# A change to a kernel

A Trainium2 kernel in raw Bass. Each change is traced through the code before it is run; then its result is given, and at the end why.

## The inputs

From the reference program:

~~~python
kernel_name = 'mk_seq_postln_d1_jaxref_r8_03d467'
~~~

The reference program's inputs, by name, type and shape:

~~~text
L0_attn_x: float32 [1, 2048, 128]
L0_attn_W_in: float32 [784, 128]
L0_attn_dt_W: float32 [16, 16]
L0_attn_dt_b: float32 [16]
L0_attn_A_log: float32 [16]
L0_attn_D_param: float32 [16]
L0_attn_W_out: float32 [128, 128]
L0_attn_norm_w: float32 [128]
L0_ffn_keys: float32 [16, 128]
L0_ffn_w1: float32 [16, 512, 128]
L0_ffn_b1: float32 [16, 512]
L0_ffn_w2: float32 [16, 128, 512]
L0_ffn_b2: float32 [16, 128]
L0_ffn_rw: float32 [16, 128]
L0_ffn_rb: float32 [16]
~~~

## The kernel

This version passes the check below. Parts that the changes do not touch are left out, as marked.

~~~python
from contextlib import ExitStack
import numpy as np
import concourse.bass as bass
from concourse import mybir
ALU = mybir.AluOpType
ACT = mybir.ActivationFunctionType
AX_X = mybir.AxisListType.X
F32 = mybir.dt.float32
BF16 = mybir.dt.bfloat16
I32 = mybir.dt.int32
U32 = mybir.dt.uint32
P = 128
D = 128
S = 2048
NT = S // P
H, HD, NS = 16, 8, 16
Q = 64
NC = P // Q
HH = H // 2
HQ = H // 4
# ... lines 21 to 28 stand in the diff
ROW = D + 3 * TOPK
RA, RI, RG = D, D + TOPK, D + 2 * TOPK
SKIP = float(4 * S * TOPK)
EPS_LN, EPS_RMS = 1e-5, 1e-6
class Step:
    def __init__(self, base, unroll, off, peeled):
        self.base, self.unroll, self.off, self.peeled = base, unroll, off, peeled
    def back(self, k):
        return Step(self.base, self.unroll, self.off - k, self.peeled)
    def val(self, mul=1, add=0):
        fixed = self.off * mul + add
        return fixed if self.peeled else self.base * (self.unroll * mul) + fixed
    def count(self):
        return self.val(1, 1)
    def slot(self, ring):
        return self.off % ring
# ... lines 45 to 50 stand in the diff
        return not self.peeled or self.off >= k
def run_steps(eng, body, n, unroll, lo, last, top=None):
    hi = lo + (n - lo) // unroll * unroll
    for s in range(lo):
        if top and s % unroll == 0:
            top(Step(0, unroll, s, True))
        body(Step(0, unroll, s, True))
    with eng.Fori(lo // unroll, hi // unroll) as i:
        if top:
            top(Step(i, unroll, 0, False))
        for u in range(unroll):
            body(Step(i, unroll, u, False))
    for s in range(hi, last):
        if top and s % unroll == 0:
            top(Step(0, unroll, s, True))
        body(Step(0, unroll, s, True))
# ... lines 67 to 71 left out
def const_table():
    p = np.arange(P)[:, None]
    cols = {}
    cols["ident"] = np.eye(P)
    same = (p // Q) == (np.arange(P)[None] // Q)
    cols["decay"] = same * ((p <= np.arange(P)[None]) * 1.0 - 0.5)
    cols["chunk0"] = np.repeat((p < Q) * 1.0, P, 1)
    cols["chunk1"] = np.repeat((p >= Q) * 1.0, P, 1)
    cols["before"] = (p < np.arange(P)[None]) * 1.0
    cols["ones"] = np.ones((P, P))
    cols["causal"] = (p % Q <= np.arange(Q)[None]) * 1.0
    cols["head4"] = (p % Q // NS == np.arange(HQ)[None]) * 1.0
    cols["head16"] = (p // NS == np.arange(H)[None] % HH) * 1.0
    cols["eids"] = np.tile(np.arange(E), (P, TOPK)) * 1.0
# ... lines 86 to 93 stand in the diff
        at[k] = (n, n + v.shape[1])
        n += v.shape[1]
        out.append(v.astype(np.float32))
    return at, np.ascontiguousarray(np.concatenate(out, 1))
SMALL = {"dt_b": (0, 16), "A_log": (16, 32), "D_param": (32, 48), "rb": (48, 64), "norm_w": (64, 65)}
def block_and_moe(nc, d, debug=None):
    at, _ = const_table()
    with ExitStack() as ctx:
        def sb(name, shape, dt=F32):
            return ctx.enter_context(nc.sbuf_tensor(name, shape, dt))
# ... lines 104 to 110 left out
        xT_all = sb("xT_all", [D, S])
# ... lines 112 to 115 left out
        kT = sb("kT", [D, 2, E])
        kw = sb("kw", [D, E])
        ksq = sb("ksq", [D, E])
        kb = sb("kb", [P, E])
        w1s = sb("w1s", [D, E, WB])
        w2s = sb("w2s", [P, E, FB, D])
# ... lines 122 to 124 left out
        def view(*shape):
            n = int(np.prod(shape))
            a = shared[:, used[0]:used[0] + n]
            used[0] += n
            if len(shape) > 1:
                names = " ".join("abcd"[:len(shape)])
                a = a.rearrange(f"p ({names}) -> p {names}", **dict(zip("abcd", shape)))
            return a
# ... lines 133 to 135 left out
        dtu, dta, dte, dtl, dts, dA = (view(NT * H) for n in range(6))
# ... lines 137 to 140 left out
        ts, gs, gx = view(NT, NC, H), view(NT * NC, H), view(NT * NC, H)
        gm = sb("gm", [P, NT * NC, H])
        before = sb("before", [P, P], BF16)
# ... lines 144 to 150 left out
        cb = [view(4, P), view(4, P)]
        cbd = [view(2, NC, HQ * Q) for i in range(2)]
        sc = [view(H, Q) for i in range(2)]
# ... lines 154 to 160 left out
        rows = two("rows", [P, ROW])
# ... lines 162 to 165 left out
        lg = two("lg", [P, E])
        v8, i8 = two("v8", [P, 8]), two("i8", [P, 8], U32)
        nv, gsum, gr = two("nv", [P, 1]), two("gsum", [P, 1]), two("gr", [P, 1])
        ge = two("ge", [P, TOPK])
        oh = two("oh", [P, TOPK, E])
        ohs = two("ohs", [P, TOPK, E])
# ... lines 172 to 181 stand in the diff
        tb = sb("tb", [P, 4, NBP])
        tbi = sb("tbi", [P, 2, NBP], I32)
        rowat = sb("rowat", [P, NBP])
        rp, g1, g2, pen = (sb(n, [P, NBP]) for n in ("rp", "g1", "g2", "pen"))
        warm = sb("warm", [P, 1])
        RB = 4
        used[0] = 0
# ... lines 189 to 194 stand in the diff
        idi = [sb(f"idi{i}", [P, 1], I32) for i in range(RB)]
        yb = [view(D), view(D)]
        yw = [view(D) for i in range(RB)]
        w1f, w2f = w1s[:].rearrange("p e f -> p (e f)"), w2s[:].rearrange("p e f d -> p (e f d)")
        def group_view(a, base, g, width):
            n = GT * width
            return a[:, base + g * n:base + (g + 1) * n].rearrange("p (t w) -> p t w", t=GT)
        y4 = [group_view(w1f, 0, g, TOPK * D) for g in range(NG)]
# ... lines 203 to 205 left out
        bank = [ctx.enter_context(nc.psum_tensor(f"bank{i}", [P, 512], F32)) for i in range(8)]
        xrows = nc.dram_tensor("xrows", (E * S, ROW), F32, kind="Internal").ap()
        yrows = nc.dram_tensor("yrows", (S * TOPK, D), F32, kind="Internal").ap()
        def c(name):
            return cst[:, at[name][0]:at[name][1]]
# ... lines 211 to 214 left out
        ld = {k: sem("ld_" + k) for k in "cst small dtlow xT0 xT1 xT2 xT3 win wout k x w1 w2 b2".split()}
# ... lines 216 to 225 left out
        sent = [sems(f"sent{k}", 2) for k in range(TOPK)]
        cnt_mm, c2, tb_mm, tab_done = (sem(n) for n in "cnt_mm c2 tb_mm tab_done".split())
        names3 = "bt_mm h_mm yb_mm bt_act w1_dve ht_act yb_dve yw_act c_id id_dve gt_dve"
        s3 = {n: sem(n) for n in names3.split()}
        got = sems("got", RB)
        put = sems("put", RB)
        names4 = "sum_fin c_fin sh_fin bn_fin ag_fin ve_fin pow_fin o_fin"
        sf = {n: sem(n) for n in names4.split()}
        y4in, oout = sems("y4in", NG), sem("oout")
        block = ctx.enter_context(nc.Block())
# ... lines 236 to 243 stand in the diff
        def _(sp):
            def load(k, dst, src):
                sp.dma_start(dst, src).then_inc(ld[k], 16)
            load("dtlow", dtlow[:], d["dtlow"])
            for g in range(4):
                load(f"xT{g}", xT_all[:, g * 4 * P:(g + 1) * 4 * P], d["xT"][:, g * 4 * P:(g + 1) * 4 * P])
            for k, dst in (("small", small), ("win", winT), ("cst", cst), ("k", kT), ("wout", woutT), ("x", x_all)):
                load(k, dst[:], d[{"win": "winT", "k": "kT", "wout": "woutT", "cst": "consts"}.get(k, k)])
            sp.wait_ge(zero_set, 1)
            sp.dma_start(xrows.rearrange("(e r) w -> r e w", e=E)[0:P, :, :],
                         zrow[:].unsqueeze(1).broadcast_to([P, E, ROW])).then_inc(zero_out, 16)
            sp.dma_start(w1s[:, :, 0:F + FB], d["w1T"]).then_inc(ld["w1"], 16)
            sp.dma_start(w1s[:, :, F + FB:WB], d["b2"].partition_broadcast(P).rearrange("p (e f) -> p e f", e=E)
                         ).then_inc(ld["b2"], 16)
            sp.dma_start(w2s[:], d["w2T"]).then_inc(ld["w2"], 16)
            sp.wait_ge(tab_done, 1)
            for k in range(TOPK):
                for j in range(2):
                    sp.wait_ge(sent[k][j], 16 * (NT // 2))
            def rows_in(s):
                b = s
                if not b.live(NBLK):
                    return
# ... lines 267 to 275 stand in the diff
                sp.dma_start(y4[g], yrows.rearrange("(g t p k) d -> g p t (k d)", g=NG, t=GT, k=TOPK)[g]
                             ).then_inc(y4in[g], 16)
        @block.tensor
        def _(pe):
            mm = pe.matmul
            pe.wait_ge(ld["dtlow"], 16)
            mm(bank[5][:, 0:H], dtlow[:, 0:D], dtlow[:, D:D + H], start=True, stop=True).then_inc(wc_mm, 1)
            pe.wait_ge(wc_cp, 1)
            for t in range(NT):
                if t % 4 == 0:
                    pe.wait_ge(ld[f"xT{t // 4}"], 16)
                m = mm(bank[6][:, t * H:(t + 1) * H], xT_all[:, t * P:(t + 1) * P], wdt[:, :], start=True, stop=True)
            m.then_inc(dtp_mm, 1)
            pe.wait_ge(wxd_done, 1)
            for t in range(NT):
                m = mm(bank[XD_BANKS[t // 4]][:, t % 4 * D:(t % 4 + 1) * D], xT_all[:, t * P:(t + 1) * P], wxd[:, :],
# ... lines 292 to 295 left out
            pe.wait_ge(ld["cst"], 16)
            mm(bank[7][:, 0:E], c("ones"), ksq[:, :], start=True, stop=True).then_inc(ksq_mm, 1)
            pe.wait_ge(s0v, 5)
            mm(bank[3][:, 0:NT * H], c("decay"), dA[:, :], start=True, stop=True)
            mm(bank[4][:, 0:256], c("chunk0"), dA[:, :], start=True, stop=True)
            mm(bank[4][:, 256:512], c("chunk1"), dA[:, :], start=True, stop=True).then_inc(dec_mm, 1)
            pe.wait_ge(xd_cp, 4)
            pe.wait_ge(kb_done, 1)
            for t in range(NT):
                m = mm(bank[Z_BANKS[t // 4]][:, t % 4 * D:(t % 4 + 1) * D], xT_all[:, t * P:(t + 1) * P],
# ... lines 306 to 308 left out
            def bank_of_z(t, n):
                if t.peeled and t.off == 0:
                    pe.wait_ge(sil_act, n)
            def project_cb(t):
                if t.had(1):
                    pe.wait_ge(s1["bd_act"], t.back(1).count())
                for k, c0 in enumerate((384, 512, 128, 256)):
                    m = mm(bank[2][:, k * P:(k + 1) * P], winT[:, c0:c0 + P], xT_all[:, bass.ds(t.val(P), P)],
# ... lines 317 to 324 left out
            def y_cross(t):
                b = t.slot(2)
                bank_of_z(t, 3)
                pe.wait_ge(s1["h_dve"], t.val(NC, 1))
# ... lines 329 to 331 left out
                for j in range(2):
                    for q in range(NC):
                        m = mm(bank[5][q * Q:(q + 1) * Q, j * 64:(j + 1) * 64], cb[b][:, j, q * Q:(q + 1) * Q],
                               hs[b][:, q, j, :], start=(j == 0), stop=False, skip_group_check=True)
                m.then_inc(s1["yc_mm"], 1)
            def y_intra(t, quarter):
                b = t.slot(2)
                for i in range(quarter * 4, quarter * 4 + 4):
# ... lines 340 to 342 left out
                    for q in range(NC):
                        r = slice(q * Q, (q + 1) * Q)
                        m = mm(bank[5][r, h * HD:(h + 1) * HD], sc[b][r, h, :], xz[b][r, q, h * HD:(h + 1) * HD],
                               start=False, stop=(i == H - 1), skip_group_check=True)
                if quarter == 3:
                    m.then_inc(s1["y_mm"], 1)
            def project(t):
# ... lines 350 to 354 left out
                mm(bank[b][:, 0:384], xT[b][:, :], winT[:, 0:384], start=True, stop=True).then_inc(s1["pj_mm"], 1)
            def tail_read(s):
                for done, t, mul, add in ((s1["res_dve"], s.back(4), 1, 1), (s1["lg_dve"], s.back(5), 1, 1),
                                          (s1["c_rb"], s.back(6), 5, 2)):
                    if t.live(NT):
                        pe.wait_ge(done, t.val(mul, add))
            def states(t):
# ... lines 362 to 365 left out
                if t.had(1):
                    pe.wait_ge(s1["c_st"], t.val(NC))
                for j in range(2):
                    m = mm(bank[7][:, j * P:(j + 1) * P], bs[b][:, j * P:(j + 1) * P],
                           xz[b][:, :, j * 64:(j + 1) * 64], start=True, stop=True)
                m.then_inc(s1["st_mm"], 1)
            def tail_free(s):
                if s.back(1).live(NT):
                    pe.wait_ge(s1["c_st"], s.back(1).val(NC, NC))
                else:
                    tail_read(s)
            def out_product(t):
                tail_free(t.back(-3))
                pe.wait_ge(s1["yt_act"], t.count())
                mm(bank[7][:, 256:384], yT[t.slot(2)][:, :], woutn[:, :], start=True, stop=True).then_inc(s1["wo_mm"], 1)
            def scores(t, j):
# ... lines 382 to 384 left out
                for q in range(NC):
                    for r in range(2):
                        half = slice(r * Q, (r + 1) * Q)
                        m = mm(bank[3 + r][q * Q:(q + 1) * Q, j * 256:(j + 1) * 256], cb[b][half, 2 + j, q * Q:(q + 1) * Q],
                               cbd[b][half, j, q, :], start=True, stop=True, skip_group_check=True)
# ... lines 390 to 398 left out
            def router(t):
                if t.peeled and not t.back(-1).live(NT):
                    tail_free(t.back(-4))
                pe.wait_ge(s1["x2t_act"], t.count())
                mm(bank[7][:, 384:384 + E], x2T[t.slot(2)][:, :], kw[:, :], start=True, stop=True).then_inc(s1["lg_mm"], 1)
            def positions(t):
                b = t.slot(2)
                if t.peeled and not t.back(-1).live(NT):
                    tail_free(t.back(-5))
                pe.wait_ge(s1["oh_dve"], t.count())
                if t.had(1):
                    pe.wait_ge(s1["c_rb"], t.back(1).val(5, 2))
                mm(bank[7][:, 400:400 + E], before[:, :], msk[b][:, :], start=True, stop=False)
                mm(bank[7][:, 400:400 + E], ones16[:, :], acc[b][:, :], start=False, stop=True).then_inc(s1["pos_mm"], 1)
# ... lines 413 to 415 left out
                         (lambda t: y_intra(t, 2), 2), (lambda t: scores(t, 1), 1), (x2_transpose, 4),
                         (lambda t: y_intra(t, 3), 2), (out_product, 3), (router, 4), (positions, 5))
                for fn, lag in order:
                    if s.back(lag).live(NT):
                        fn(s.back(lag))
            pe.wait_ge(ld["win"], 16)
            run_steps(pe, step, NT, 2, LO1, N1)
            pe.wait_ge(s1["c_rb"], (NT - 1) * 5 + 1)
            mm(bank[0][:, 0:E], ones16[:, :], acc[NT % 2][:, :], start=True, stop=True).then_inc(cnt_mm, 1)
            pe.wait_ge(c2, 18)
# ... lines 426 to 432 stand in the diff
            def hidden(b):
                u, w = b.slot(2), w1c[b.slot(RB)]
                pe.wait_ge(s3["bt_act"], b.count())
# ... lines 436 to 446 stand in the diff
                    pe.wait_ge(s3["yb_dve"], b.back(2).count())
                for f in range(FB):
                    m = mm(bank[5 + u][:, 0:D], hT[u][:, f * P:(f + 1) * P], w2s[:, bass.ds(ex, 1), f, :],
                           start=(f == 0), stop=(f == FB - 1))
                m.then_inc(s3["yb_mm"], 1)
            def step3(s):
                for fn, lag in ((rows_transpose, -1), (hidden, 0), (expert_out, 1)):
                    if s.back(lag).live(NBLK):
                        fn(s.back(lag))
            pe.wait_ge(tab_done, 1)
# ... lines 457 to 463 stand in the diff
            for g in range(NG):
                mm(bank[g][:, 0:GT * D].rearrange("p (t d) -> p t d", t=GT), ident,
                   x2_all[:, g * GT:(g + 1) * GT, :], start=True, stop=False)
            for g in range(NG):
                pe.wait_ge(y4in[g], 16)
                for k in (2, 3):
                    mm(bank[g][:, 0:GT * D].rearrange("p (t d) -> p t d", t=GT), ident,
                       y4[g][:, :, k * D:(k + 1) * D], start=False, stop=False)
                pe.wait_ge(sf["c_fin"], g + 1)
                mm(bank[g][:, 0:GT * D].rearrange("p (t d) -> p t d", t=GT), ident, s4[g],
                   start=False, stop=True).then_inc(sf["sum_fin"], 1)
        @block.vector
        def _(ve):
            tt, ts_, stt = ve.tensor_tensor, ve.tensor_scalar, ve.scalar_tensor_tensor
            ve.memset(zrow[:], 0.0).then_inc(zero_set, 1)
            for i in range(2):
# ... lines 480 to 485 stand in the diff
            ve.wait_ge(ld["small"], 16)
            ve.wait_ge(ld["win"], 16)
            tt(wxd[:].rearrange("p (h w) -> p h w", h=H), winT[:, 0:D].rearrange("p (h w) -> p h w", h=H),
               sm("D_param").unsqueeze(2).broadcast_to([P, H, HD]), ALU.mult).then_inc(wxd_done, 1)
            ve.wait_ge(ld["k"], 16)
            tt(ksq[:], kT[:, 0, :], kT[:, 0, :], ALU.mult).then_inc(ksq_done, 1)
            stt(out=kw[:], in0=kT[:, 0, :], scalar=2.0, in1=kT[:, 1, :], op0=ALU.mult, op1=ALU.add)
            ve.wait_ge(ld["cst"], 16)
            ve.tensor_copy(before[:], c("before"))
            ve.tensor_copy(ones16[:], c("ones")).then_inc(bf_done, 1)
            ve.wait_ge(ld["small"], 16)
# ... lines 497 to 499 left out
            def over_tiles(a):
                return a.unsqueeze(1).broadcast_to([P, NT, H])
            tt(v3(dtu), bank[6][:, 0:NT * H].rearrange("p (t h) -> p t h", t=NT), over_tiles(sm("dt_b")),
               ALU.add).then_inc(s0v, 1)
            ve.wait_ge(s0v, 1)
            stt(out=dta[:], in0=dtu[:], scalar=-1.0, in1=dtu[:], op0=ALU.mult, op1=ALU.min).then_inc(s0v, 1)
# ... lines 506 to 512 left out
            tt(kb[:], sm("rb"), bank[7][:, 0:E], ALU.subtract).then_inc(kb_done, 1)
            ve.wait_ge(ld["wout"], 16)
            ts_(woutn[:], woutT[:], sm("norm_w"), None, ALU.mult).then_inc(wo_done0, 1)
            ve.wait_ge(s0a, 3)
            stt(out=dts[:], in0=dtu[:], scalar=0.0, in1=dtl[:], op0=ALU.max, op1=ALU.add).then_inc(s0v, 1)
            ve.wait_ge(s0v, 3)
            stt(out=v3(dA), in0=v3(dts), scalar=-1.0, in1=over_tiles(expA[:]), op0=ALU.mult,
                op1=ALU.mult).then_inc(s0v, 2)
# ... lines 521 to 528 left out
            tt(gs[:, 0:NT * NC - 1, :], tsq[:, 0:NT * NC - 1, :], tsq[:, 1:NT * NC, :], ALU.add).then_inc(s0v, 1)
            ve.wait_ge(s0a, 5)
            tt(fB[:].rearrange("p t h -> p (t h)"), dts[:], fE[:], ALU.mult)
            ve.wait_ge(s0a, 6)
            tt(gm[:], gx[:], c("head16").unsqueeze(1).broadcast_to([P, NT * NC, H]), ALU.mult).then_inc(gm_done, 1)
            ve.wait_ge(gm_done, 1)
            def y_scale(t):
# ... lines 536 to 540 left out
                tt(by_head(yr[b][:]), by_head(bank[5][:, 0:D]), factor(fC, t), ALU.mult).then_inc(s1["y_sc"], 1)
            def y_add(t):
                b = t.slot(2)
                ve.wait_ge(s1["y_sc"], t.count())
                tt(yr[b][:], yr[b][:], of_tile(xd_all, t), ALU.add).then_inc(s1["y_add"], 1)
            def of_tile(a, t):
                return a[:, bass.ds(t.val(), 1), :].rearrange("p o d -> p (o d)")
            def by_head(a):
                return a.rearrange("p (h w) -> p h w", h=H)
            def factor(f, t, r=slice(0, P)):
                return f[r, bass.ds(t.val(), 1), :].rearrange("p o h -> p (o h)").unsqueeze(2).broadcast_to(
                    [r.stop - r.start, H, HD])
            def take_x(t):
# ... lines 554 to 557 left out
                for q in range(NC):
                    r = slice(q * Q, (q + 1) * Q)
                    m = tt(by_head(xz[b][r, q, :]), by_head(bank[b][r, 0:D]), factor(fB, t, r), ALU.mult)
# ... lines 561 to 563 left out
            def carry_sum(t, q):
# ... lines 565 to 568 left out
                if q == 1 or t.had(1):
                    ve.wait_ge(s1["h_dve"], t.val(NC, q))
                tt(st[q][:], hs[b][:, q, :, :], sv[:, :, q, :], ALU.add).then_inc(s1["c_st"], 1)
            def carry_scale(t, q):
# ... lines 573 to 576 left out
                ve.wait_ge(s1["c_st"], t.val(NC, q + 1))
                g = gm[:, bass.ds(t.val(NC, q), 1), :].rearrange("p o h -> p (o h)").unsqueeze(2)
                tt(states_after(t, q).rearrange("p j (h w) -> p (j h) w", h=HH),
                   st[q][:].rearrange("p j (h w) -> p (j h) w", h=HH),
                   g.broadcast_to([P, H, HD]), ALU.mult).then_inc(s1["h_dve"], 1)
            def residual(t):
# ... lines 583 to 589 left out
                tt(res[b][:], bank[7][:, 256:384], x_all[:, bass.ds(t.val(), 1), :].rearrange("p o d -> p (o d)"),
                   ALU.add).then_inc(s1["res_dve"], 1)
# ... lines 592 to 594 left out
            def res_moments(t):
                wait_apart(ve, [(s1["c_ln"], t.val(2, 1))], clr, 1)
                ve.bn_aggr(mv[t.slot(2)][:], bn[t.slot(2)][:]).then_inc(s1["c_ln"], 1)
            def res_var(t):
                ve.wait_ge(s1["c_ln"], t.val(2, 2))
                if t.had(2):
                    ve.wait_ge(s1["pow2"], t.back(2).count())
                ts_(vre[t.slot(2)][:], mv[t.slot(2)][:, 1:2], EPS_LN, None, ALU.add).then_inc(s1["ve_dve"], 1)
            def causal(t, j):
# ... lines 604 to 608 left out
                tt(heads, bank[3 + j][:, :].rearrange("p (j h i) -> p j h i", j=2, h=HQ),
                   c("causal").unsqueeze(1).unsqueeze(1).broadcast_to([P, 2, HQ, Q]), ALU.mult).then_inc(s1[f"sm{j}_dve"], 1)
            def mean_square(t):
# ... lines 612 to 615 left out
                ts_(ms[b][:], ss[b][:], 1.0 / D, EPS_RMS, ALU.mult, ALU.add).then_inc(s1["ms_dve"], 1)
            def gated(t):
# ... lines 618 to 623 left out
                stt(out=yg[b][:], in0=yr[b][:], scalar=rs[b][:, 0:1], in1=of_tile(sil_all, t), op0=ALU.mult,
                    op1=ALU.mult).then_inc(s1["yg_dve"], 1)
            def normed(t):
# ... lines 627 to 632 left out
                ts_(x2[b][:], res[b][:], mv[b][:, 0:1], rv[b][:, 0:1], ALU.subtract,
                    ALU.mult).then_inc(s1["x2_dve"], 1)
            def logits(t):
# ... lines 636 to 641 left out
                stt(out=lg[b][:], in0=bank[7][:, 384:384 + E], scalar=xsq[b][:, 0:1], in1=kb[:], op0=ALU.subtract,
                    op1=ALU.add).then_inc(s1["lg_dve"], 1)
# ... lines 644 to 648 left out
            def best_ids(t):
                b = t.slot(2)
                wait_apart(ve, [(s1["c_ra"], t.val(3, 1))], clr, 1)
                ve.max_index(i8[b][:], v8[b][:], lg[b][:]).then_inc(s1["c_ra"], 1)
                ts_(nv[b][:], v8[b][:, 0:1], -1.0, None, ALU.mult).then_inc(s1["gate_dve"], 1)
            def one_hot(t):
                b = t.slot(2)
                ve.wait_ge(s1["c_ra"], t.val(3, 2))
                tt(oh[b][:], c("eids").rearrange("p (k e) -> p k e", k=TOPK),
                   i8[b][:, 0:TOPK].unsqueeze(2).broadcast_to([P, TOPK, E]), ALU.is_equal).then_inc(s1["c_ra"], 1)
            def chosen(t):
                b = t.slot(2)
                ve.wait_ge(s1["c_ra"], t.val(3, 3))
                if t.had(2):
                    ve.wait_ge(s1["pos_mm"], t.back(2).count())
                with nc.allow_low_precision("0/1 values"):
                    ve.tensor_reduce(msk[b][:], oh[b][:].rearrange("p k e -> p e k"), AX_X, ALU.add).then_inc(s1["oh_dve"], 1)
            def pack_row(t):
                b = t.slot(2)
                if t.had(2):
                    for k in range(TOPK):
                        ve.wait_ge(sent[k][b], t.back(2).dma(2))
                ve.wait_ge(s1["oh_dve"], t.count())
                ve.tensor_copy(rows[b][:, RA:RI], i8[b][:, 0:TOPK])
                ve.tensor_copy(rows[b][:, RI:RG], c("tokid").rearrange("p (t k) -> p t k", t=NT)
                               [:, bass.ds(t.val(), 1), :].rearrange("p o k -> p (o k)"))
            def place(t):
                b = t.slot(2)
                ve.wait_ge(s1["pos_mm"], t.count())
                if t.had(1):
                    ve.wait_ge(s1["c_rb"], t.val(5))
                tt(acc[1 - b][:], acc[b][:], msk[b][:], ALU.add).then_inc(s1["c_rb"], 1)
                tt(pos[b][:], bank[7][:, 400:400 + E], c("ebase"), ALU.add).then_inc(s1["c_rb"], 1)
            def place_of_chosen(t):
                b = t.slot(2)
                ve.wait_ge(s1["c_rb"], t.val(5, 2))
                tt(ohs[b][:], oh[b][:], pos[b][:].unsqueeze(1).broadcast_to([P, TOPK, E]), ALU.mult).then_inc(s1["c_rb"], 1)
# ... lines 686 to 688 left out
            def slots(t):
                ve.wait_ge(s1["c_rb"], t.val(5, 3))
                ve.tensor_reduce(slf[t.slot(2)][:], ohs[t.slot(2)][:], AX_X, ALU.add).then_inc(s1["c_rb"], 1)
            def gates(t):
                b = t.slot(2)
                ve.wait_ge(s1["c_gate"], t.count())
                ts_(rows[b][:, RG:ROW], ge[b][:], gr[b][:, 0:1], None, ALU.mult).then_inc(s1["c_rb"], 1)
            def slots_out(t):
                ve.wait_ge(s1["c_rb"], t.val(5, 4))
                ve.tensor_copy(sli[t.slot(2)][:], slf[t.slot(2)][:]).then_inc(s1["slot_dve"], 1)
            def step(s):
                for fn, lag in ((residual, 4), (logits, 5), (place, 6), (res_stats, 4), (best, 5),
# ... lines 701 to 708 left out
                        fn(s.back(lag))
            ve.wait_ge(ld["x"], 16)
            ve.wait_ge(s0a, 6)
            run_steps(ve, step, NT, 2, LO1, N1)
            links = [0]
            def link(ins):
# ... lines 715 to 760 stand in the diff
                ve.wait_ge(s3["c_id"], b.count())
                if b.had(RB):
                    ve.wait_ge(s3["id_dve"], b.back(RB).count())
                    ve.wait_ge(s3["yw_act"], b.back(RB).count())
                ve.tensor_reduce(idg[r][:], sel8[u][:], AX_X, ALU.add).then_inc(s3["gt_dve"], 1)
            def row_ids(b):
                r = b.slot(RB)
# ... lines 768 to 779 stand in the diff
                u = b.slot(2)
# ... lines 781 to 786 stand in the diff
                    if s.back(lag).live(NBLK):
                        fn(s.back(lag))
# ... lines 789 to 795 stand in the diff
            def stats(g):
                ve.wait_ge(sf["sum_fin"], g + 1)
                for t in range(GT):
                    m = ve.bn_stats(bn4[:, g * GT + t, :], bank[g][:, t * D:(t + 1) * D])
                m.then_inc(sf["bn_fin"], 1)
            def moments(g):
# ... lines 802 to 805 left out
            def variances(g):
                r = slice(g * GT, (g + 1) * GT)
                ve.wait_ge(sf["ag_fin"], g + 1)
                ts_(ve4[:, r], mv4[:, r, 1:2].rearrange("p t o -> p (t o)"), EPS_LN, None, ALU.add).then_inc(sf["ve_fin"], 1)
            def shifts(g):
                r = slice(g * GT, (g + 1) * GT)
                ve.wait_ge(sf["pow_fin"], g + 1)
                stt(out=sh4[:, r], in0=mv4[:, r, 0:1].rearrange("p t o -> p (t o)"), scalar=-1.0, in1=rv4[:, r],
                    op0=ALU.mult, op1=ALU.mult).then_inc(sf["sh_fin"], 1)
# ... lines 815 to 819 left out
        def _(ac):
            act, cp = ac.activation, ACT.Copy
            def x_copy(t):
                if t.had(2):
                    ac.wait_ge(s1["pj_mm"], t.back(2).count())
                act(xT[t.slot(2)][:], xT_all[:, bass.ds(t.val(P), P)], cp).then_inc(s1["xt_act"], 1)
            ac.wait_ge(ld["xT0"], 16)
            x_copy(Step(0, 2, 0, True))
            x_copy(Step(0, 2, 1, True))
            ac.wait_ge(ld["small"], 16)
# ... lines 830 to 833 left out
            ac.wait_ge(ld["cst"], 16)
            act(dtl[:], dte[:], ACT.Ln, bias=c("ones")[:, 0:1]).then_inc(s0a, 1)
# ... lines 836 to 844 left out
            def x2_keep(t):
                ac.wait_ge(s1["x2_dve"], t.count())
                act(x2_all[:, bass.ds(t.val(), 1), :].rearrange("p o d -> p (o d)"), x2[t.slot(2)][:],
                    cp).then_inc(s1["x2k_act"], 1)
            def cb_copy(t):
# ... lines 850 to 852 left out
                if t.peeled and t.off == 0:
# ... lines 854 to 881 left out
            def row_copy(t):
                b = t.slot(2)
                ac.wait_ge(s1["x2k_act"], t.count())
                if t.had(2):
                    for k in range(TOPK):
                        ac.wait_ge(sent[k][b], t.back(2).dma(2))
                act(rows[b][:, 0:D], x2_all[:, bass.ds(t.val(), 1), :].rearrange("p o d -> p (o d)"),
# ... lines 889 to 897 left out
            def gate_exp(t):
                b = t.slot(2)
                ac.wait_ge(s1["gate_dve"], t.count())
                if t.had(2):
                    ac.wait_ge(s1["c_rb"], t.back(2).val(5, 5))
                act(ge[b][:], v8[b][:, 0:TOPK], ACT.Exp, bias=nv[b][:, 0:1], accum_out=gsum[b][:, 0:1]).then_inc(s1["ge_act"], 1)
# ... lines 904 to 908 left out
            run_steps(ac, step, NT - 2, 2, LO1, N1)
            act(warm[:], c("ones")[:, 0:1], ACT.Gelu)
            def bt_copy(b):
                ac.wait_ge(s3["bt_mm"], b.count())
                if b.had(2):
                    ac.wait_ge(s3["h_mm"], b.back(2).count())
                act(xbT[b.slot(2)][:], bank[0][:, 0:P], cp).then_inc(s3["bt_act"], 1)
            def gelu(b):
                u, w = b.slot(2), w1c[b.slot(RB)]
# ... lines 918 to 923 stand in the diff
                m.then_inc(s3["ht_act"], 1)
            def weigh(b):
                u, r = b.slot(2), b.slot(RB)
                ac.wait_ge(s3["yb_dve"], b.count())
                ac.wait_ge(s3["gt_dve"], b.count())
                if b.had(RB):
                    ac.wait_ge(put[r], b.back(RB).dma(RB))
                act(yw[r][:], yb[u][:], cp, scale=idg[r][:, 1:2]).then_inc(s3["yw_act"], 1)
            def step3(s):
                for fn, lag in ((bt_copy, -1), (gelu, 0), (weigh, 2)):
# ... lines 934 to 940 stand in the diff
                    at_t = g * GT + t
                    m = act(o4[g][:, t, :], bank[g][:, t * D:(t + 1) * D], ACT.Identity, scale=rv4[:, at_t:at_t + 1],
                            bias=sh4[:, at_t:at_t + 1])
                m.then_inc(sf["o_fin"], 1)
                ac.wait_ge(sf["o_fin"], g + 1)
                ac.dma_start(d["out"].rearrange("(g t p) d -> g p t d", g=NG, t=GT)[g], o4[g]).then_inc(oout, 16)
            ac.wait_ge(oout, 16 * NG)
        @block.gpsimd
        def _(po):
            po.wait_ge(ld["cst"], 16)
            mhalf = c("mhalf")[:, 0:1]
            def power(src, dst, ready, done, t):
                po.wait_ge(ready, t.count())
                po.tensor_tensor(dst[t.slot(2)][:], src[t.slot(2)][:], mhalf, ALU.pow).then_inc(done, 1)
            def pow_rms(t):
                if t.had(2):
                    po.wait_ge(s1["yg_dve"], t.back(2).count())
                power(ms, rs, s1["ms_dve"], s1["pow1"], t)
            def pow_ln(t):
                if t.had(2):
                    po.wait_ge(s1["x2_dve"], t.back(2).count())
                power(vre, rv, s1["ve_dve"], s1["pow2"], t)
            def send(t):
                b = t.slot(2)
                wait_apart(po, [(s1["slot_dve"], t.count()), (s1["row_act"], t.count())], zero_out, 16)
                for k in range(TOPK):
                    po.indirect_dma_start(out=xrows, out_offset=bass.IndirectOffsetOnAxis(ap=sli[b][:, k:k + 1], axis=0),
                                          in_=rows[b][:, :], in_offset=None).then_inc(sent[k][b], 16)
# ... lines 969 to 971 left out
                        fn(s.back(lag))
            po.wait_ge(zero_out, 16)
            run_steps(po, step, NT, 2, LO1, N1)
            def give(b):
                r = b.slot(RB)
                wait_apart(po, [(s3["yw_act"], b.count()), (s3["id_dve"], b.count())], zero_out, 16)
# ... lines 978 to 984 stand in the diff
                po.tensor_tensor(rv4[:, r], ve4[:, r], c("mhalf"), ALU.pow).then_inc(sf["pow_fin"], 1)
_OUT = ((1, 2048, 128), "float32")
def kernel(**inputs):
    import numpy as _np
    import concourse.bacc as _bacc
    from concourse import mybir as _mybir
# ... lines 991 to 994 left out
    def rep(v):
        return _np.broadcast_to(v[None, :], (P, v.shape[0]))
    def flat(v):
        return _np.ascontiguousarray(v)
    host = {
# ... lines 1000 to 1008 left out
        "w1T": flat(_np.concatenate([a["L0_ffn_w1"].transpose(2, 0, 1),
                                     a["L0_ffn_b1"].reshape(E, FB, P).transpose(2, 0, 1)], 2)),
        "w2T": flat(a["L0_ffn_w2"].transpose(2, 0, 1).reshape(FB, P, E, D).transpose(1, 2, 0, 3)),
# ... lines 1012 to 1015 left out
    d["out"] = nc.dram_tensor("out_0", (S, D), F32, kind="ExternalOutput").ap()
# ... lines 1017 to 1019 left out
~~~

## The check

Each version is built for the chip and then run in the instruction-level simulator with its race detector on. The run must end, and the outputs must be finite and agree with the reference within bounds. A version can fail by a data race, a semaphore race, a deadlock, NaN or inf, wrong values, a read of memory that it has not written, or a refusal by the build. The simulator fills memory that was never written with NaN and refuses most reads of bytes that still belong to an earlier tile.

## Change 1, to the kernel above

~~~diff
--- before.py
+++ after.py
@@ -21,8 +21,10 @@
 E, TOPK, F = 16, 4, 512
 HEADS = (0, 1, 2, 3, 8, 9, 10, 11, 4, 5, 6, 7, 12, 13, 14, 15)
 FB = F // P
-NBLK = S * TOPK // P + E - 1
-NBP = NBLK + 1
+NF, NM = S * TOPK // P, E // 2
+NBLK = NF + NM
+NBP = NF + 2 * NM
+HB = P // 2
 WB = F + FB + D
 GT = 2
 NG = NT // GT
@@ -45,6 +47,14 @@
     def dma(self, ring):
         turn = self.off // ring
         return 16 * (turn + 1) if self.peeled else self.base * (16 * (self.unroll // ring)) + 16 * (turn + 1)
+    def mixed(self):
+        return self.peeled and self.off >= NF
+    def entry(self, h):
+        return NF + 2 * (self.off - NF) + h
+    def rows_got(self, ring):
+        if not self.mixed():
+            return self.dma(ring)
+        return 16 * (NF // ring) + 32 * ((self.off - NF) // ring + 1)
     def live(self, n):
         return not self.peeled or 0 <= self.off < n
     def had(self, k):
@@ -86,8 +96,16 @@
     cols["ebase"] = np.tile(np.arange(E) * S, (P, 1)) * 1.0
     cols["tokid"] = (np.arange(NT)[None] * P + p)[:, :, None] * TOPK + np.arange(TOPK)[None, None] * 1.0
     cols["tokid"] = cols["tokid"].reshape(P, NT * TOPK)
+    half = (p >= NF) * 1.0
+    place = p - NF * half
     cols["part"] = p * 1.0
-    cols["part128"] = p * 128.0
+    cols["part64"] = p % HB * 1.0
+    cols["place"] = place
+    cols["rows"] = place * (P - HB * half)
+    cols["nlen"] = HB * half - P
+    cols["of_full"] = 1.0 - 3.0 * half
+    cols["of_half"] = half
+    cols["past_full"] = P * half
     cols["mhalf"] = np.full((P, 2), -0.5)
     at, out, n = {}, [], 0
     for k, v in cols.items():
@@ -172,10 +190,13 @@
         msk, acc = two("msk", [P, E], BF16), two("acc", [P, E], BF16)
         pos = two("pos", [P, E])
         slf, sli = two("slf", [P, TOPK]), two("sli", [P, TOPK], I32)
-        cnt, nbf, cum = sb("cnt", [P, E]), sb("nbf", [P, E]), sb("cum", [P, E])
-        cnti, nbi = sb("cnti", [P, E], I32), sb("nbi", [P, E], I32)
-        cmp_, cnb, eeq, cnn = (sb(n, [P, E]) for n in ("cmp_", "cnb", "eeq", "cnn"))
-        ev, ib, nb_ = sb("ev", [P, 1]), sb("ib", [P, 1]), sb("nb_", [P, 1])
+        nbf, cum = sb("nbf", [P, 2, E]), sb("cum", [P, E])
+        cnti, nbi = sb("cnti", [P, E], I32), sb("nbi", [P, 2, E], I32)
+        fulls, cumu, cumx = sb("fulls", [P, E + 1]), sb("cumu", [P, E]), sb("cumx", [P, E])
+        own = sb("own", [P, 2, E])
+        cmp_, cnb, eeq, cnn = sb("cmp_", [P, E]), sb("cnb", [P, E]), sb("eeq", [P, E]), sb("cnn", [P, 2, E])
+        ev, ib, nbg = sb("ev", [P, 1]), sb("ib", [P, 1]), sb("nbg", [P, 2])
+        em, pm = sb("em", [P, NM]), sb("pm", [P, NM])
         ecl, lo_, t1, t2 = (sb(n, [P, 1]) for n in ("ecl", "lo_", "t1", "t2"))
         stt_ = sb("stt_", [P, 1])
         dg = sb("dg", [P, 4, NBP])
@@ -189,6 +210,8 @@
         xb = [view(ROW) for i in range(RB)]
         xbT = [view(P), view(P)]
         w1c = [view(WB) for i in range(RB)]
+        w1d = [view(WB) for i in range(2)]
+        w2d = [view(FB, D) for i in range(2)]
         hT = [view(F), view(F)]
         sel8 = two("sel8", [P, 2, TOPK])
         idg = [sb(f"idg{i}", [P, 2]) for i in range(RB)]
@@ -236,8 +259,10 @@
         N1, N3 = NT + 6, NBLK + 2
         LO1, LO3 = 8, 8
         def expert_of(engine, b):
+            return expert_at(engine, b.val())
+        def expert_at(engine, k):
             _, regs = nc.values_load_multi_w_load_instructions(
-                tbi[0:1, 0, bass.ds(b.val(), 1)], engines=[engine], min_val=0,
+                tbi[0:1, 0, bass.ds(k, 1)], engines=[engine], min_val=0,
                 max_val=E - 1, skip_runtime_bounds_check_because="the table holds counts cut to E - 1")
             return regs[0]
         @block.sync
@@ -267,9 +292,15 @@
                 if b.had(RB):
                     sp.wait_ge(s3["bt_mm"], b.back(RB).count())
                     sp.wait_ge(s3["gt_dve"], b.back(RB).count())
+                if b.mixed():
+                    for h in range(2):
+                        r = sp.value_load(tbi[0:1, 1, bass.ds(b.entry(h), 1)], min_val=0, max_val=E * S - HB)
+                        sp.dma_start(xb[b.slot(RB)][h * HB:(h + 1) * HB, :], xrows[bass.ds(r, HB), :]
+                                     ).then_inc(got[b.slot(RB)], 16)
+                    return
                 r = sp.value_load(tbi[0:1, 1, bass.ds(b.val(), 1)], min_val=0, max_val=E * S - P)
                 sp.dma_start(xb[b.slot(RB)][:], xrows[bass.ds(r, P), :]).then_inc(got[b.slot(RB)], 16)
-            run_steps(sp, rows_in, NBLK, 4, LO3, NBLK)
+            run_steps(sp, rows_in, NF, 4, LO3, NBLK)
             for j in range(RB):
                 sp.wait_ge(put[j], 16 * ((NBLK + RB - 1 - j) // RB))
             for g in range(NG):
@@ -426,7 +457,7 @@
             mm(bank[0][:, 64:64 + 4 * NBP], c("ones"), dg[:].rearrange("p k b -> p (k b)"),
                start=True, stop=True).then_inc(tb_mm, 1)
             def rows_transpose(b):
-                pe.wait_ge(got[b.slot(RB)], b.dma(RB))
+                pe.wait_ge(got[b.slot(RB)], b.rows_got(RB))
                 if b.had(1):
                     pe.wait_ge(s3["bt_act"], b.back(1).count())
                 pe.transpose(bank[0][:, 0:P], xb[b.slot(RB)][:, 0:D], ident).then_inc(s3["bt_mm"], 1)
@@ -436,11 +467,29 @@
                 pe.wait_ge(s3["w1_dve"], b.count())
                 if b.had(2):
                     pe.wait_ge(s3["ht_act"], b.back(2).count())
+                if b.mixed():
+                    for f in range(FB):
+                        for h, wh in enumerate((w, w1d[u])):
+                            m = mm(bank[1 + u][:, f * P + h * HB:f * P + (h + 1) * HB], wh[:, f * P:(f + 1) * P],
+                                   xbT[u][:, h * HB:(h + 1) * HB], start=True, stop=True, skip_group_check=True)
+                    m.then_inc(s3["h_mm"], 1)
+                    return
                 for f in range(FB):
                     m = mm(bank[1 + u][:, f * P:(f + 1) * P], w[:, f * P:(f + 1) * P], xbT[u][:, :], start=True, stop=True)
                 m.then_inc(s3["h_mm"], 1)
             def expert_out(b):
                 u = b.slot(2)
+                if b.mixed():
+                    ex = expert_at(mybir.EngineType.PE, b.entry(0))
+                    pe.wait_ge(s3["ht_act"], b.count())
+                    pe.wait_ge(s3["yb_dve"], b.back(2).count())
+                    for f in range(FB):
+                        for h in range(2):
+                            m = mm(bank[5 + u][h * HB:(h + 1) * HB, 0:D], hT[u][:, f * P + h * HB:f * P + (h + 1) * HB],
+                                   w2d[u][:, f, :] if h else w2s[:, bass.ds(ex, 1), f, :], start=(f == 0), stop=(f == FB - 1),
+                                   skip_group_check=True)
+                    m.then_inc(s3["yb_mm"], 1)
+                    return
                 ex = expert_of(mybir.EngineType.PE, b)
                 pe.wait_ge(s3["ht_act"], b.count())
                 if b.had(2):
@@ -457,7 +506,7 @@
             pe.wait_ge(ld["w1"], 16)
             pe.wait_ge(ld["w2"], 16)
             rows_transpose(Step(0, 4, 0, True))
-            run_steps(pe, step3, NBLK - 4, 4, LO3, N3)
+            run_steps(pe, step3, NF - 1, 4, LO3, N3)
             pe.wait_ge(s3["bt_act"], NBLK)
             pe.wait_ge(s3["ht_act"], NBLK)
             pe.wait_ge(s3["yb_dve"], NBLK)
@@ -480,6 +529,7 @@
                 ve.memset(xz[i][:], 0.0)
                 ve.memset(acc[i][:], 0.0)
                 ve.memset(hs[i][:], 0.0)
+            ve.memset(fulls[:, 0:1], 0.0)
             ve.memset(gs[:, NT * NC - 1, :], 0.0).then_inc(clr, 1)
             ve.wait_ge(wc_mm, 1)
             ve.tensor_copy(wdt[:], bank[5][:, 0:H]).then_inc(wc_cp, 1)
@@ -715,46 +765,58 @@
                 links[0] += 1
                 ins.then_inc(c2, 1)
                 ve.wait_ge(c2, links[0])
-            def floor128(dst, src):
-                link(ts_(cnti[:], src, float(P - 1), None, ALU.add))
-                link(ts_(nbi[:], cnti[:], 7, None, ALU.arith_shift_right))
-                link(ve.tensor_copy(dst, nbi[:]))
+            cnt = own[:, 0, :]
             ve.wait_ge(cnt_mm, 1)
-            link(ve.tensor_copy(cnt[:], bank[0][:, 0:E]))
-            floor128(nbf[:], cnt[:])
-            link(ve.tensor_tensor_scan(cum[:], c("ones")[:, 0:E], nbf[:], 0.0, ALU.mult, ALU.add))
-            link(ts_(cmp_[:], cum[:], c("part"), None, ALU.is_le))
-            link(ve.tensor_reduce(ev[:], cmp_[:], AX_X, ALU.add))
-            link(tt(cnb[:], cmp_[:], nbf[:], ALU.mult))
-            link(ve.tensor_reduce(ib[:], cnb[:], AX_X, ALU.add))
+            link(ve.tensor_copy(cnt, bank[0][:, 0:E]))
+            link(ts_(cnti[:], cnt, float(HB - 1), None, ALU.add))
+            ts_(nbi[:, 0, :], cnti[:], 7, None, ALU.arith_shift_right)
+            link(ts_(nbi[:, 1, :], cnti[:], 6, None, ALU.arith_shift_right))
+            link(ve.tensor_copy(nbf[:], nbi[:]))
+            ve.tensor_tensor_scan(cumu[:], c("ones")[:, 0:E], nbf[:, 1, :], 0.0, ALU.mult, ALU.add)
+            link(ve.tensor_tensor_scan(cum[:], c("ones")[:, 0:E], nbf[:, 0, :], 0.0, ALU.mult, ALU.add))
+            link(ts_(fulls[:, 1:E + 1], cum[:], float(NF), None, ALU.min))
+            ts_(cumu[:], cumu[:], c("of_half"), None, ALU.mult)
+            link(tt(own[:, 1, :], fulls[:, 1:E + 1], fulls[:, 0:E], ALU.subtract))
+            link(stt(out=cumx[:], in0=fulls[:, 1:E + 1], scalar=c("of_full"), in1=cumu[:], op0=ALU.mult, op1=ALU.add))
+            link(ts_(cmp_[:], cumx[:], c("place"), None, ALU.is_le))
+            ve.tensor_reduce(ev[:], cmp_[:], AX_X, ALU.add)
+            link(tt(cnb[:], cmp_[:], cumx[:], ALU.mult))
+            ve.tensor_reduce(ib[:], cnb[:], AX_X, ALU.max)
             link(ts_(eeq[:], c("eids")[:, 0:E], ev[:, 0:1], None, ALU.is_equal))
-            link(tt(cnn[:], eeq[:], cnt[:], ALU.mult))
-            link(ve.tensor_reduce(nb_[:], cnn[:], AX_X, ALU.add))
-            link(ts_(ecl[:], ev[:], float(E - 1), None, ALU.min))
-            link(stt(out=lo_[:], in0=ib[:], scalar=-float(P), in1=c("part128"), op0=ALU.mult, op1=ALU.add))
-            link(stt(out=t1[:], in0=nb_[:], scalar=-float(P), in1=lo_[:], op0=ALU.add, op1=ALU.min))
+            ts_(ecl[:], ev[:], float(E - 1), None, ALU.min)
+            link(tt(cnn[:], eeq[:].unsqueeze(1).broadcast_to([P, 2, E]), own[:], ALU.mult))
+            stt(out=t2[:], in0=ib[:], scalar=c("nlen"), in1=c("rows"), op0=ALU.mult, op1=ALU.add)
+            link(ve.tensor_reduce(nbg[:], cnn[:], AX_X, ALU.add))
+            nb_ = nbg[:, 0:1]
+            link(stt(out=lo_[:], in0=nbg[:, 1:2], scalar=c("past_full"), in1=t2[:], op0=ALU.mult, op1=ALU.add))
+            link(stt(out=t1[:], in0=nb_, scalar=c("nlen"), in1=lo_[:], op0=ALU.add, op1=ALU.min))
             link(ts_(stt_[:], t1[:], 0.0, None, ALU.max))
-            for k, v in enumerate((ecl, stt_, lo_, nb_)):
+            for k, v in enumerate((ecl, stt_, lo_, nbg)):
                 m = ts_(dg[:, k, :], ident[:, 0:NBP], v[:, 0:1], None, ALU.mult)
             link(m)
-            link(ts_(t2[:], t1[:], 0.0, None, ALU.max))
             ve.wait_ge(tb_mm, 1)
             link(ve.tensor_copy(tb[:].rearrange("p k b -> p (k b)"), bank[0][:, 64:64 + 4 * NBP]))
             link(stt(out=rowat[:], in0=tb[:, 0, :], scalar=float(S), in1=tb[:, 1, :], op0=ALU.mult, op1=ALU.add))
             link(ve.tensor_copy(tbi[:, 0, :], tb[:, 0, :]))
             ve.tensor_copy(tbi[:, 1, :], rowat[:]).then_inc(tab_done, 1)
-            link(ts_(rp[:], tb[:, 1, :], c("part"), None, ALU.add))
+            ts_(rp[:, 0:NF], tb[:, 1, 0:NF], c("part"), None, ALU.add)
+            link(ts_(rp[:, NF:NBP], tb[:, 1, NF:NBP], c("part64"), None, ALU.add))
             link(tt(g1[:], rp[:], tb[:, 2, :], ALU.is_ge))
             link(tt(g2[:], rp[:], tb[:, 3, :], ALU.is_lt))
             link(tt(rp[:], g1[:], g2[:], ALU.mult))
             link(ts_(pen[:], rp[:], -SKIP, SKIP, ALU.mult, ALU.add))
+            for h in range(2):
+                r = slice(h * HB, (h + 1) * HB)
+                ve.tensor_copy(em[r, :], tb[r, 0, NF + h:NBP:2])
+                m = ve.tensor_copy(pm[r, :], pen[r, NF + h:NBP:2])
+            link(m)
             def ids(b):
                 u, r = b.slot(2), b.slot(RB)
                 x = xb[r]
-                ve.wait_ge(got[r], b.dma(RB))
+                ve.wait_ge(got[r], b.rows_got(RB))
                 if b.had(2):
                     ve.wait_ge(s3["gt_dve"], b.back(2).count())
-                eid = tb[:, 0, bass.ds(b.val(), 1)]
+                eid = em[:, b.off - NF:b.off - NF + 1] if b.mixed() else tb[:, 0, bass.ds(b.val(), 1)]
                 stt(out=sel8[u][:], in0=x[:, RA:RI].unsqueeze(1).broadcast_to([P, 2, TOPK]), scalar=eid,
                     in1=x[:, RI:ROW].rearrange("p (w k) -> p w k", w=2), op0=ALU.is_equal,
                     op1=ALU.mult).then_inc(s3["c_id"], 1)
@@ -768,12 +830,24 @@
                 ve.wait_ge(s3["gt_dve"], b.count())
                 if b.had(RB):
                     ve.wait_ge(put[r], b.back(RB).dma(RB))
-                tt(idi[r][:], idg[r][:, 0:1], pen[:, bass.ds(b.val(), 1)], ALU.add).then_inc(s3["id_dve"], 1)
+                skip = pm[:, b.off - NF:b.off - NF + 1] if b.mixed() else pen[:, bass.ds(b.val(), 1)]
+                tt(idi[r][:], idg[r][:, 0:1], skip, ALU.add).then_inc(s3["id_dve"], 1)
             def take_w1(b):
                 r = b.slot(RB)
                 if b.had(RB):
                     ve.wait_ge(s3["ht_act"], b.back(RB).count())
                     ve.wait_ge(s3["yb_dve"], b.back(RB).count())
+                if b.mixed():
+                    ve.wait_ge(s3["ht_act"], b.back(2).count())
+                    ve.wait_ge(s3["yb_dve"], b.back(2).count())
+                    if b.off == NF:
+                        ve.wait_ge(ld["w2"], 16)
+                    for h, to in enumerate((w1c[r], w1d[b.slot(2)])):
+                        ex = expert_at(mybir.EngineType.DVE, b.entry(h))
+                        ve.tensor_copy(to[:], w1s[:, bass.ds(ex, 1), :].rearrange("p o f -> p (o f)"))
+                    ve.tensor_copy(w2d[b.slot(2)][:], w2s[:, bass.ds(ex, 1), :, :].rearrange("p o f d -> p (o f) d")
+                                   ).then_inc(s3["w1_dve"], 1)
+                    return
                 ve.tensor_copy(w1c[r][:], w1s[:, bass.ds(expert_of(mybir.EngineType.DVE, b), 1), :].rearrange("p o f -> p (o f)")
                                ).then_inc(s3["w1_dve"], 1)
             def out_bias(b):
@@ -781,6 +855,12 @@
                 ve.wait_ge(s3["yb_mm"], b.count())
                 if b.had(2):
                     ve.wait_ge(s3["yw_act"], b.back(2).count())
+                if b.mixed():
+                    for h, wh in enumerate((w1c[b.slot(RB)], w1d[u])):
+                        r = slice(h * HB, (h + 1) * HB)
+                        m = tt(yb[u][r, :], bank[5 + u][r, 0:D], wh[r, F + FB:WB], ALU.add)
+                    m.then_inc(s3["yb_dve"], 1)
+                    return
                 tt(yb[u][:], bank[5 + u][:, 0:D], w1c[b.slot(RB)][:, F + FB:WB], ALU.add).then_inc(s3["yb_dve"], 1)
             def step3(s):
                 for fn, lag in ((ids, 0), (take_w1, -1), (row_ids, 2), (out_bias, 2)):
@@ -789,7 +869,7 @@
             ve.wait_ge(ld["w1"], 16)
             ve.wait_ge(ld["b2"], 16)
             take_w1(Step(0, 4, 0, True))
-            run_steps(ve, step3, NBLK - 4, 4, LO3, N3)
+            run_steps(ve, step3, NF - 1, 4, LO3, N3)
             def sums(g):
                 ve.wait_ge(y4in[g], 16)
                 tt(s4[g], y4[g][:, :, 0:D], y4[g][:, :, D:2 * D], ALU.add).then_inc(sf["c_fin"], 1)
@@ -918,6 +998,13 @@
                 ac.wait_ge(s3["h_mm"], b.count())
                 if b.had(2):
                     ac.wait_ge(s3["yb_mm"], b.back(2).count())
+                if b.mixed():
+                    for f in range(FB):
+                        for h, wh in enumerate((w, w1d[u])):
+                            at_h = slice(f * P + h * HB, f * P + (h + 1) * HB)
+                            m = act(hT[u][:, at_h], bank[1 + u][:, at_h], ACT.Gelu, bias=wh[:, F + f:F + f + 1])
+                    m.then_inc(s3["ht_act"], 1)
+                    return
                 for f in range(FB):
                     m = act(hT[u][:, f * P:(f + 1) * P], bank[1 + u][:, f * P:(f + 1) * P], ACT.Gelu,
                             bias=w[:, F + f:F + f + 1])
@@ -934,7 +1021,7 @@
                     if s.back(lag).live(NBLK):
                         fn(s.back(lag))
             bt_copy(Step(0, 4, 0, True))
-            run_steps(ac, step3, NBLK - 4, 4, LO3, N3)
+            run_steps(ac, step3, NF - 1, 4, LO3, N3)
             for g in range(NG):
                 ac.wait_ge(sf["sh_fin"], g + 1)
                 for t in range(GT):
@@ -978,7 +1065,7 @@
                 po.indirect_dma_start(out=yrows, out_offset=bass.IndirectOffsetOnAxis(ap=idi[r][:, 0:1], axis=0),
                                       in_=yw[r][:, :], in_offset=None, bounds_check=S * TOPK - 1,
                                       oob_is_err=False).then_inc(put[r], 16)
-            run_steps(po, give, NBLK, 4, LO3, NBLK)
+            run_steps(po, give, NF, 4, LO3, NBLK)
             for g in range(NG):
                 r = slice(g * GT, (g + 1) * GT)
                 po.wait_ge(sf["ve_fin"], g + 1)
~~~

### Trace

1. Hunks in order.
- Constants: `NF, NM = 64, 8`, `NBLK = 72` (was 79), `NBP = 80` (unchanged), `HB = 64`.
- `Step`: `mixed`, `entry`, `rows_got`.
- `const_table`: `part64`, `place`, `rows`, `nlen`, `of_full`, `of_half`, `past_full`; `part128` goes.
- SBUF: new `nbf`, `nbi`, `fulls`, `cumu`, `cumx`, `own`, `cnn`, `nbg`, `em`, `pm`; `w1d`, `w2d` in the shared region.
- `expert_at`; SP loads two half blocks for mixed steps, with 32 on `got`.
- PE: mixed `hidden` (banks 1, 2), mixed `expert_out` (banks 5, 6); loop bounds `NF - 1`.
- VE: memset of `fulls`, rewritten table chain on `c2`, `em`/`pm`, mixed `ids`, `row_ids`, `take_w1`, `out_bias`.
- ACT: mixed `gelu`; ACT and gpsimd loop bounds.

2. Capacity of the split. Per expert, fulls are `(cnt+63)>>7` and half units `(cnt+63)>>6`, which is ceil(cnt/64). The leftover is 0 or 1 per expert while the sum of fulls stays at 64 or less, so at most 16 halves. If the cap at `NF` cuts in, the units total at most (8192 + 16*63)/64, that is 143, and 143 - 128 = 15. The 2*NM = 16 entries suffice.

3. Table values by hand. Partition 5: place 5, rows 640, nlen -128, of_full 1, of_half 0, so `cumx` = fulls. Partition 66: place 2, rows 128, nlen -64, of_full -2, so `cumx` = cumu - 2*fulls, which never decreases. With cnt = 150: one full; the half has lo = 128, start = min(150 - 64, 128) = 86, and rows below 128 are masked by `rp >= lo`. An unused entry has nbg = 0, start 0, and no row passes `rp < 0`. Short experts read rows that `zrow` filled, since rows 0..127 of each expert are zeroed. The values agree with the intent.

4. Who writes `fulls[:, 0:1]` before `own` reads it? `ve.memset(fulls[:, 0:1], 0.0)`, at the start of the same queue before the `clr` increment. `cumu` is written ahead of the linked `cum` scan, and its in-place multiply follows that link; `cumx` reads it after the link on `own`. Each unlinked operation has a later linked VE operation between it and its reader.

5. The handshake with PE for the table. PE runs, unchanged:
`pe.wait_ge(c2, 18)`
then `mm(bank[0][:, 64:64 + 4 * NBP], ...).then_inc(tb_mm, 1)`.
Each `link` adds one to `c2`. Does the new chain still reach 18 before VE stops on `tb_mm`?
Old chain: cnt 1; `floor128` 2, 3, 4; scan 5; cmp_ 6; ev 7; cnb 8; ib 9; eeq 10; cnn 11; nb_ 12; ecl 13; lo_ 14; t1 15; stt_ 16; dg 17; t2 18. It matches the constant, with `link(ts_(t2[:], t1[:], 0.0, ...))` the eighteenth.

6. New chain, counting only the calls wrapped in `link`:
cnt 1; cnti 2; nbi[:, 1] 3; nbf 4; cum scan 5; fulls 6; own 7; cumx 8; cmp_ 9; cnb 10; eeq 11; cnn 12; nbg 13; lo_ 14; t1 15; stt_ 16; `link(m)` after the dg loop 17.
Plain calls without an increment: nbi[:, 0], cumu scan, cumu multiply, ev, ib, ecl, t2 and the first three writes of the `dg` loop. The next line is `ve.wait_ge(tb_mm, 1)`. The old eighteenth call is deleted, and t2 moved earlier as an unlinked `stt`. So `c2` stands at 17 when VE reaches that wait.

7. Can anything else raise `c2`? In the printed code `c2` is incremented only inside `link`, and `links = [0]` is set just before it. The later links (tb copy, rowat and so on) stand after `ve.wait_ge(tb_mm, 1)` on the same in-order queue. `tb_mm` is incremented only by the matmul behind PE's wait. PE waits for 18 while VE holds at 17 and waits for PE. `tab_done` never fires, so SP, and PE's own later code, stop as well. The cycle does not depend on timing or on the drawn counts.

8. Remaining places. Shared space: `w1d` adds 2*644 and `w2d` 2*512 floats, 2312. With `xb` 560, `xbT` 256, `w1c` 2576, `hT` 1024, `yb` 256, `yw` 512 the phase holds 7496 floats. `shared` has 8960 columns. The second phase fits.

9. Loop bounds: `run_steps(..., NF - 1, 4, 8, N3)` gives hi = 8 + 55//4*4 = 60. The last loop step is s = 59, and lag -1 touches block 60, below 64. Mixed blocks 64..71 are therefore always peeled. For SP, hi = 64 exactly. `rows_got(4)` at block 64 is 16*16 + 32 = 288: sixteen full loads of 16 and two halves. At block 68 it is 320. Each `put` gets 18 increments, matching `(72 + 3 - j)//4`.

10. Mixed engine work. `expert_out` writes bank 5+u partitions 0..63 and 64..127. These are different quadrants, so `start` in one half leaves the other alone: the Trainium skill's PSUM page puts the cleared region at bank by written quadrants. In `hidden`, the two halves of a bank are single start/stop matmuls on disjoint columns, so nothing accumulates across them. `take_w1` waits for `ht_act` and `yb_dve` of two blocks back before it rewrites `w1d` and `w2d`; that `yb_dve` follows `yb_mm`, so PE has finished reading `w2d`. `w2s` is covered by `ld["w2"]` at b.off == NF. Nothing in the block phase fails on these lines, though it is never reached.

11. Weighing. The only fault found is the missing eighteenth increment: PE at `c2 >= 18`, VE at `tb_mm >= 1`, `c2` at 17. It is certain on every schedule and sits ahead of all the new block code. The forecast is that the run stops in the table phase and never ends.

Verdict before the run: it deadlocks (chance of passing: 3 in 100).

### Result

The version deadlocked.

~~~text
DeadlockException: Deadlock detected!
simulate(): machine quiescent with 27 timeline(s) still parked — deadlock:
  core 0 I-1550: parked on SemWait { wait: SyncWait { sync_type: semaphore, id: 187, ant_name: Some("c2"), wait_mode: sem_ge_imm, wait_value: Some(18), wait_reg: None }, receive_overhead_ns: 29 }
  core 0 I-3844: parked on SemWait { wait: SyncWait { sync_type: semaphore, id: 188, ant_name: Some("tb_mm"), wait_mode: sem_ge_imm, wait_value: Some(1), wait_reg: None }, receive_overhead_ns: 7 }
[cut]
~~~

## Trying a fix

Steps 5 to 7 found this: I-1550 is PE's wait for `c2` at 18, I-3844 VE's wait for `tb_mm` at 1, and `c2` stops at 17. PE must wait for 17. Behind it, mixed `take_w1` awaits a later `out_bias` on its own queue; it needs moving.

~~~diff
--- before.py
+++ after.py
@@ -454,5 +454,5 @@
             pe.wait_ge(s1["c_rb"], (NT - 1) * 5 + 1)
             mm(bank[0][:, 0:E], ones16[:, :], acc[NT % 2][:, :], start=True, stop=True).then_inc(cnt_mm, 1)
-            pe.wait_ge(c2, 18)
+            pe.wait_ge(c2, 17)
             mm(bank[0][:, 64:64 + 4 * NBP], c("ones"), dg[:].rearrange("p k b -> p (k b)"),
                start=True, stop=True).then_inc(tb_mm, 1)
@@ -864,5 +864,11 @@
                 tt(yb[u][:], bank[5 + u][:, 0:D], w1c[b.slot(RB)][:, F + FB:WB], ALU.add).then_inc(s3["yb_dve"], 1)
             def step3(s):
-                for fn, lag in ((ids, 0), (take_w1, -1), (row_ids, 2), (out_bias, 2)):
+                def take_full(b):
+                    if not b.mixed():
+                        take_w1(b)
+                def take_mixed(b):
+                    if b.mixed():
+                        take_w1(b)
+                for fn, lag in ((ids, 0), (take_full, -1), (row_ids, 2), (out_bias, 2), (take_mixed, 0)):
                     if s.back(lag).live(NBLK):
                         fn(s.back(lag))
~~~

The seventeenth link follows the last `dg` write, so PE reads a finished table. At step 63 `take_w1` for block 64 would await `yb_dve` 63, while `out_bias` had reached only block 60. Moved to lag 0 behind `out_bias` of block s - 2, it finds both two-deep buffers free, and PE's `hidden` of that block still follows. No space is added. What remains open is an access refused in the mixed blocks, which have never run. Chance of passing: 83 in 100.

The patched version passed the check.

The run confirms both hunks together: the table phase and the mixed blocks now finish with agreeing outputs (the patched version was not run on a chip). No run tested the `take_mixed` hunk alone; the code's order supports it. The patch cures the fault and keeps the change's split. It gives up the one-step lead of the weight copies in mixed blocks, which now follow `out_bias` of block s - 2. No speed was measured.

## Why change 1 failed

The rule comes from the code: a wait may ask for at most as many increments as can happen before its own result is required. Before the change, the linked `t2` after the `dg` loop supplied the last one. The seventeenth now follows the writes of `dg`, so the matmul still waits for its operand.

The second rule is that an engine's wait can count only increments that do not depend on later calls in its own queue. The full blocks keep it, since their `take_w1` looks `RB`, that is four, blocks back, just as far as lag -1 and the `out_bias` lag of 2 allow. The mixed blocks looked two back.

A chip would hang too: the Trainium skill's page on debugging hangs names unsatisfiable semaphore waits as a cause.

The trace in hindsight. The forecast of the trace was right. Steps 5 to 7 decided it, and they hold.

Step 10 is false in "Nothing in the block phase fails on these lines". For block 64, `take_w1` runs in step 63, when `out_bias` has finished block 60 and `yb_dve` is 61, while `b.back(2).count()` is 63. Only later calls in the same queue could supply the rest. No run showed this second deadlock by itself; the patched version moves the call and passes.

The results do not settle steps 2, 3, 8 and 9 one by one; the numbers of steps 2, 3 and 9 recount correctly.

To carry over. When a change rewrites a chain whose increments another engine counts by a fixed number, recount them up to the first wait on that engine's answer. When it adds a wait on a semaphore that the same queue increments, compare the lags in the step order to see whether that increment comes earlier.
